# A change to a kernel

A Trainium2 kernel in Tile for eight cores. Each change is traced through the code before it is run; then its result is given, and at the end why.

## The inputs

From the reference program:

~~~python
kernel_name = 'mk_macaron_d1_jaxref_r8_72aaf0'
_drawn_inputs = setup_float32
def setup_float32(seed: int=0):
    np.random.seed(seed)
    _w = jnp.asarray
    def _L0_attn_setup():
        import jax, jax.numpy as jnp
        import numpy as np
        N_HEADS = 16
        ROPE_BASE = 10000.0
        def _rope(x):
            B, L, H, Dh = x.shape
            half = Dh // 2
            inv_freq = 1.0 / ROPE_BASE ** (jnp.arange(0, half, dtype=jnp.float32) / half)
            ang = jnp.arange(L, dtype=jnp.float32)[:, None] * inv_freq[None, :]
            cos = jnp.concatenate([jnp.cos(ang), jnp.cos(ang)], axis=-1).astype(x.dtype)
            sin = jnp.concatenate([jnp.sin(ang), jnp.sin(ang)], axis=-1).astype(x.dtype)
            cos = cos[None, :, None, :]
            sin = sin[None, :, None, :]
            x1, x2 = (x[..., :half], x[..., half:])
            rot = jnp.concatenate([-x2, x1], axis=-1)
            return x * cos + rot * sin
        key = jax.random.key(0)
        k1, k2, k3 = jax.random.split(key, 3)
        B, L, D = (2, 256, 128)
        x = jax.random.normal(k1, (B, L, D), dtype=jnp.float32)
        w_qkv = jax.random.normal(k2, (3 * D, D), dtype=jnp.float32) * D ** (-0.5)
        w_out = jax.random.normal(k3, (D, D), dtype=jnp.float32) * D ** (-0.5)
        return {'x': x, 'w_qkv': w_qkv, 'w_out': w_out}
    _L0_attn_in = _L0_attn_setup()
    def _L0_ffn_setup():
        import jax, jax.numpy as jnp
        import numpy as np
        B, S, D, E, F = (2, 256, 128, 14, 256)
        key = jax.random.key(0)
        k = jax.random.split(key, 4)
        h = jax.random.normal(k[0], (B, S, D), dtype=jnp.float32)
        router_w = jax.random.normal(k[1], (D, E), dtype=jnp.float32) * 0.02
        w1 = jax.random.uniform(k[2], (E, D, F), dtype=jnp.float32, minval=-1.0, maxval=1.0) * float(np.sqrt(6.0 / D))
        w2 = jax.random.uniform(k[3], (E, F, D), dtype=jnp.float32, minval=-1.0, maxval=1.0) * float(np.sqrt(6.0 / F))
        b1 = jnp.zeros((E, F), dtype=jnp.float32)
        b2 = jnp.zeros((E, D), dtype=jnp.float32)
        return {'h': h, 'router_w': router_w, 'w1': w1, 'b1': b1, 'w2': w2, 'b2': b2}
    _L0_ffn_in = _L0_ffn_setup()
    _d = {'L0_attn_x': _L0_attn_in['x'], 'L0_attn_w_qkv': _L0_attn_in['w_qkv'], 'L0_attn_w_out': _L0_attn_in['w_out'], 'L0_ffn_router_w': _L0_ffn_in['router_w'], 'L0_ffn_w1': _L0_ffn_in['w1'], 'L0_ffn_b1': _L0_ffn_in['b1'], 'L0_ffn_w2': _L0_ffn_in['w2'], 'L0_ffn_b2': _L0_ffn_in['b2']}
    _x0 = _d['L0_attn_x']
    _d['L0_attn_x'] = jax.random.normal(jax.random.fold_in(jax.random.key(0), 1), (4, 1024, 128), dtype=_x0.dtype)
    del _x0
    return _d
def setup_float32(seed=0):
    import zlib
    import numpy as np
    out = dict(_drawn_inputs(seed))
    spreads = {'L0_ffn_b1': (0.0, 0.711), 'L0_ffn_b2': (0.0, 0.684)}
    factors = {}
    for name, (base, spread) in spreads.items():
        noise = np.random.default_rng([zlib.crc32(name.encode()), seed]).standard_normal(out[name].shape)
        drawn = base * np.exp(spread * noise) if base else spread * noise
        out[name] = jnp.asarray(drawn.astype(out[name].dtype))
    for name, factor in factors.items():
        out[name] = (out[name] * factor).astype(out[name].dtype)
    return out
def setup_inputs():
    return {k: jnp.asarray(v).astype(jnp.bfloat16) for k, v in setup_float32(0).items()}
~~~

## The kernel

This version passes the check below.

~~~python
from functools import partial
import numpy as np
import ml_dtypes
import concourse.tile as tile
from concourse import mybir
import concourse.bass as bass
from concourse.libnrt import (
    PhysicalAddress,
    get_dma_mask_from_physical,
    logical_to_physical_core_id,
)
BF = mybir.dt.bfloat16
F32 = mybir.dt.float32
U32 = mybir.dt.uint32
AF = mybir.ActivationFunctionType
OP = mybir.AluOpType
ENG = mybir.EngineType
NE = 14
SCALE = 8.0 ** -0.5
SAFE = 64.0
def input_shard_spec():
    return {"L0_attn_x": (("core_a", "core_b"), "hbm", None)}
def _tables():
    p = np.arange(128)
    d = p % 8
    inv = 1.0 / 10000.0 ** (np.arange(4, dtype=np.float32) / 4.0)
    ang = np.arange(1024, dtype=np.float32)[:, None] * inv[None, :].astype(np.float32)
    perm = (4 * np.arange(128)[None, :] + np.arange(4)[:, None]).reshape(-1)
    perm = np.concatenate([perm, 512 + perm])
    c, s = np.cos(ang)[perm], np.sin(ang)[perm]
    cos = c[:, d % 4].T
    sin = s[:, d % 4].T
    tab = np.zeros((2, 128, 1024), np.float32)
    for h in range(2):
        tab[h, :, :512] = cos[:, h * 512 : h * 512 + 512]
        tab[h, :, 512:] = sin[:, h * 512 : h * 512 + 512]
    cf = np.zeros((128, 176), np.float32)
    cf[:, :14] = np.arange(14)[None, :]
    cf[:, 160:] = p[:, None] // 8 == np.arange(16)[None, :]
    cf[:, 18:22] = -0.5
    cf[:, 22] = np.e
    cf[:, 32:160] = np.eye(128)
    cb = np.eye(128).astype(np.float32)
    sel = np.zeros((NE, NE, 128), np.float32)
    for e in range(NE):
        sel[e, e, :] = 1.0
    bf = ml_dtypes.bfloat16
    blk = p[:, None] // 8 == p[None, :] // 8
    blob = np.concatenate([cf.view(bf), cb.astype(bf), blk.astype(bf)], axis=1)
    return tab.astype(bf), blob, sel.astype(bf)
def kernel(tc, ins, outs):
    nc = tc.nc
    x_in, out = ins["L0_attn_x"], outs[0]
    tab_np, cb_np, sel_np = _tables()
    tab_d = nc.inline_tensor(tab_np, name="rope_tab")
    cb_d = nc.inline_tensor(cb_np, name="const_bf16")
    sel_d = nc.inline_tensor(sel_np, name="const_sel")
    pid = nc.sync.partition_id()
    with (
        tc.sbuf_pool(name="const", bufs=1) as cp,
        tc.sbuf_pool(name="work", bufs=2) as wp,
        tc.sbuf_pool(name="probs", bufs=8) as prp,
        tc.psum_pool(name="ps", bufs=1) as pp,
    ):
        x0 = cp.tile([128, 4, 128], BF, name="x0")
        nc.sync.dma_start(out=x0[:], in_=x_in[0].rearrange("(p t) d -> p t d", t=4))
        cblob = cp.tile([128, 608], BF, name="cblob")
        nc.scalar.dma_start(out=cblob[:], in_=cb_d[:, :])
        w1 = cp.tile([128, NE, 256], BF, name="w1")
        nc.sync.dma_start(out=w1[:], in_=ins["L0_ffn_w1"][:, :, :].rearrange("e d f -> d e f"))
        rw = cp.tile([128, NE], BF, name="rw")
        nc.scalar.dma_start(out=rw[:], in_=ins["L0_ffn_router_w"][:, :])
        sel = cp.tile([NE, NE, 128], BF, name="sel")
        nc.scalar.dma_start(out=sel[:], in_=sel_d[:, :, :])
        bias = cp.tile([NE, 384], BF, name="bias")
        wq = cp.tile([128, 4, 128], BF, name="wq")
        nc.scalar.dma_start(
            out=wq[:, :3], in_=ins["L0_attn_w_qkv"][:, :].rearrange("(c p) d -> p c d", p=128)
        )
        nc.scalar.dma_start(out=wq[:, 3], in_=ins["L0_attn_w_out"][:, :])
        w2 = cp.tile([128, NE, 2, 128], BF, name="w2")
        nc.sync.dma_start(
            out=w2[:], in_=ins["L0_ffn_w2"][:, :, :].rearrange("e (p c) d -> p e c d", c=2)
        )
        tab = cp.tile([128, 1024], BF, name="tab")
        nc.sync.dma_start(
            out=tab[:], in_=tab_d[bass.ds(pid % 2, 1), :, :].rearrange("o p f -> p (o f)")
        )
        cf = cblob[:, :352].bitcast(F32)
        ident = cblob[:, 352:480]
        blk = cblob[:, 480:]
        identf = cf[:, 32:160]
        iota = cf[:, :NE]
        neghalf = cf[:, 18:22]
        w1v = w1[:].rearrange("d e (f c) -> d e c f", c=2)
        b1v = bias[:, :256].rearrange("e (f c) -> e c f", c=2)
        b2v = bias[:, 256:]
        warm = cp.tile([128, 512], BF, name="warm")
        nc.vector.memset(warm[:], 0.0)
        def keep_warm(k, tag="acc"):
            pz = pp.tile([128, 512], F32, tag=tag, name="pz")
            for _ in range(k):
                nc.tensor.matmul(pz[:], warm[:, :128], warm[:], start=True, stop=True)
        vaug = cp.tile([128, 8, 4, 4, 32], BF, name="vaug")
        vflat = vaug[:].rearrange("p k i (w jj) c -> p k (i w) jj c", jj=2)
        nc.gpsimd.memset(vaug[:, :4], 0.0)
        nc.vector.memset(vaug[:, 4:], 0.0)
        nc.gpsimd.dma_start(out=bias[:, :256], in_=ins["L0_ffn_b1"][:, :])
        nc.gpsimd.dma_start(out=bias[:, 256:], in_=ins["L0_ffn_b2"][:, :])
        wT = cp.tile([128, 6, 128], BF, name="wT")
        def prep_weights():
            pw = pp.tile([128, 4, 128], BF, tag="o", name="pw")
            for c in range(4):
                nc.tensor.transpose(pw[:, c], wq[:, c], ident)
            nc.scalar.copy(wT[:, :4], pw[:])
            for c in range(2):
                src = wT[:, c].rearrange("p (h t u) -> p h t u", t=2, u=4)
                dst = wT[:, 4 + c].rearrange("p (h t u) -> p h t u", t=2, u=4)
                nc.gpsimd.tensor_scalar(dst[:, :, 0], src[:, :, 1], -1.0, 1.0, op0=OP.mult, op1=OP.mult)
                nc.gpsimd.tensor_copy(dst[:, :, 1], src[:, :, 0])
        relaxed = [False]
        busy = set()
        def layernorm(xs, T):
            st = wp.tile([128, T, 6], F32, tag=f"st{T}", name="st")
            mv = wp.tile([128, T, 2], F32, tag=f"mv{T}", name="mv")
            for t in range(T):
                nc.vector.bn_stats(st[:, t], xs[:, t])
            for t in range(T):
                nc.vector.bn_aggr(mv[:, t], st[:, t])
            ve = wp.tile([128, T], F32, tag=f"ve{T}", name="ve")
            nc.vector.tensor_scalar(ve[:], mv[:, :, 1], 1e-5, None, op0=OP.add)
            rs = wp.tile([128, T], F32, tag=f"rs{T}", name="rs")
            nc.gpsimd.tensor_tensor(rs[:], ve[:], neghalf[:, :T], op=OP.pow)
            yield
            if relaxed[0]:
                yield
            h = wp.tile([128, T, 128], BF, tag=f"h{T}", name="h")
            for t in range(T):
                nc.vector.tensor_scalar(
                    h[:, t], xs[:, t], mv[:, t, 0:1], rs[:, t : t + 1], op0=OP.subtract, op1=OP.mult
                )
            return h
        def transposed(h, T, key):
            ps = pp.tile([128, T, 128], BF, tag="m", name="psT")
            for t in range(T):
                nc.tensor.transpose(ps[:, t], h[:, t], ident)
            hT = wp.tile([128, T * 128], BF, tag=f"hT{key}", name="hT", bufs=4)
            nc.vector.tensor_copy(hT[:], ps[:].rearrange("p t n -> p (t n)"))
            return hT
        def front(xs, T, use_act):
            n = T * 128
            h = yield from layernorm(xs, T)
            yield
            hT = transposed(h, T, f"f{T}")
            yield
            lg = pp.tile([128, T, 16], F32, tag="m", name="lg")
            for t in range(T):
                nc.tensor.matmul(lg[:, t, :NE], hT[:, t * 128 : t * 128 + 128], rw[:], start=True, stop=True)
            ls = wp.tile([128, T, NE], F32, tag=f"ls{T}", name="ls")
            nc.vector.tensor_copy(ls[:], lg[:, :, :NE])
            mx = wp.tile([128, T, 8], F32, tag=f"mx{T}", name="mx")
            ix = wp.tile([128, T, 8], U32, tag=f"ix{T}", name="ix")
            oh = wp.tile([128, T, NE], BF, tag=f"oh{T}", name="oh")
            for t in range(T):
                nc.vector.max(mx[:, t], ls[:, t])
            for t in range(T):
                nc.vector.max_index(ix[:, t], mx[:, t], ls[:, t])
            ixf = wp.tile([128, T], F32, tag=f"ixf{T}", name="ixf")
            nc.vector.tensor_copy(ixf[:], ix[:, :, 0])
            for t in range(T):
                nc.vector.tensor_scalar(oh[:, t], iota, ixf[:, t : t + 1], None, op0=OP.is_equal)
            yield
            if relaxed[0]:
                yield
            po = pp.tile([NE, n], BF, tag="m", name="po")
            for t in range(T):
                nc.tensor.transpose(po[:, t * 128 : t * 128 + 128], oh[:, t], ident)
            ohT = wp.tile([NE, n], BF, tag=f"ohT{T}", name="ohT", bufs=4)
            nc.vector.tensor_copy(ohT[:], po[:])
            yield
            sh = wp.tile([128, T, NE], F32, tag=f"sh{T}", name="sh")
            nc.gpsimd.tensor_tensor(
                sh[:], ls[:], mx[:, :, 0:1].to_broadcast([128, T, NE]), op=OP.subtract
            )
            ex = wp.tile([128, T, NE], F32, tag=f"ex{T}", name="ex", bufs=4)
            if use_act:
                nc.scalar.activation(ex[:], sh[:], AF.Exp)
            else:
                nc.gpsimd.tensor_tensor(
                    ex[:], cf[:, 22:23].unsqueeze(1).to_broadcast([128, T, NE]), sh[:], op=OP.pow
                )
            return hT[:], ohT[:], ex
        def gate(ex, T):
            sm = wp.tile([128, T], F32, tag=f"sm{T}", name="sm")
            nc.vector.reduce_sum(sm[:], ex[:], axis=mybir.AxisListType.X)
            gw = wp.tile([128, T], F32, tag=f"gw{T}", name="gw")
            nc.vector.reciprocal(gw[:], sm[:])
            nc.vector.tensor_scalar(gw[:], gw[:], 0.5, None, op0=OP.mult)
            return gw
        def masks_by_dma(M, ohT, T):
            n = T * 128
            dr = tc.dram_tile([NE, n], BF)
            nc.sync.dma_start(out=dr[:, :], in_=ohT)
            nc.sync.dma_start(out=M, in_=dr.unsqueeze(0).to_broadcast([128, NE, n]))
        def hidden(T, tag):
            busy.add(tag)
            return pp.tile([128, 2, T * 128], F32, tag=tag, name="hid")
        def masks(T):
            return wp.tile([128, NE, T * 128], BF, tag=f"M{T}", name="M")
        def moe_up(T, hT, ohT, M, hid, per, lead=2, by_pe=False, pool=0):
            n = T * 128
            xm = wp.tile([128, NE, n], BF, tag=f"xm{T}", name="xm")
            chunks = [range(e0, min(e0 + per, NE)) for e0 in range(0, NE, per)]
            def prepare(es):
                ee = slice(es[0], es[-1] + 1)
                if by_pe:
                    pm = pp.tile([128, per, n], F32, tag="S", name="pm", bufs=2)
                    for e in es:
                        nc.tensor.matmul(pm[:, e - es[0]], sel[:, e], ohT, start=True, stop=True)
                    nc.scalar.copy(M[:, ee], pm[:, : len(es)])
                eng = nc.gpsimd if es[0] < pool * per else nc.vector
                eng.tensor_tensor(
                    xm[:, ee], M[:, ee], hT.unsqueeze(1).to_broadcast([128, len(es), n]), op=OP.mult
                )
            def up(es):
                for e in es:
                    for c in range(2):
                        nc.tensor.matmul(
                            hid[:, c], w1v[:, e, c], xm[:, e], start=(e == 0 and c == 0), stop=False,
                            skip_group_check=True,
                        )
            for k in range(min(lead, len(chunks))):
                prepare(chunks[k])
            for k in range(len(chunks)):
                yield 1
                if k + lead < len(chunks):
                    prepare(chunks[k + lead])
                up(chunks[k])
            yield
            for c in range(2):
                nc.tensor.matmul(hid[:, c], b1v[:, c], ohT, start=False, stop=(c == 1), skip_group_check=True)
        def first_up(hT, ohT, M, hid, between):
            xm = wp.tile([128, NE, 256], BF, tag="xm2", name="xm")
            cuts = [0, 2, 4, 8, 12, 14]
            def mask(k):
                e0, e1 = cuts[k], cuts[k + 1]
                pm = pp.tile([128, 4, 256], F32, tag="S", name="pm", bufs=2)
                for e in range(e0, e1):
                    nc.tensor.matmul(pm[:, e - e0], sel[:, e], ohT, start=True, stop=True)
                nc.scalar.copy(M[:, e0:e1], pm[:, : e1 - e0])
            def mul(k):
                ee = slice(cuts[k], cuts[k + 1])
                nc.vector.tensor_tensor(
                    xm[:, ee], M[:, ee], hT.unsqueeze(1).to_broadcast([128, cuts[k + 1] - cuts[k], 256]), op=OP.mult
                )
            def up(k):
                for e in range(cuts[k], cuts[k + 1]):
                    for c in range(2):
                        nc.tensor.matmul(
                            hid[:, c], w1v[:, e, c], xm[:, e], start=(e == 0 and c == 0), stop=False,
                            skip_group_check=True,
                        )
            mask(0)
            mask(1)
            mul(0)
            keep_warm(3)
            between()
            mask(2)
            keep_warm(1)
            up(0)
            mul(1)
            mask(3)
            up(1)
            mul(2)
            mask(4)
            up(2)
            mul(3)
            mul(4)
            up(3)
            up(4)
            for c in range(2):
                nc.tensor.matmul(hid[:, c], b1v[:, c], ohT, start=False, stop=(c == 1), skip_group_check=True)
        def moe_gelu(hid, T):
            g = wp.tile([128, 2, T * 128], BF, tag=f"g{T}", name="g")
            nc.scalar.activation(g[:], hid[:], AF.Gelu)
            busy.discard("hid")
            return g
        def moe_down(xs, T, res, ohTs, exs, M, g, on_act, pool=()):
            n = T * 128
            per = T // len(ohTs)
            def bias2():
                for u, ohT in enumerate(ohTs):
                    s = slice(u * per * 128, (u + 1) * per * 128)
                    a = (ohT, b2v) if T == 1 else (b2v, ohT)
                    nc.tensor.matmul(po2[:, s], *a, start=False, stop=True, skip_group_check=True)
            def gates():
                gs = [gate(ex, per) for ex in exs]
                return [gs[t // per][:, t % per : t % per + 1] for t in range(T)]
            gm = wp.tile([128, NE, 2, n], BF, tag=f"gm{T}", name="gm")
            po2 = pp.tile([128, n], F32, tag="o", name="po2")
            busy.add("o")
            step = 2 if T == 2 else 4
            chunks = [range(e0, min(e0 + step, NE)) for e0 in range(0, NE, step)]
            def masked(es):
                ee, ne = slice(es[0], es[-1] + 1), len(es)
                eng = nc.gpsimd if es[0] // step in pool else nc.vector
                eng.tensor_tensor(
                    gm[:, ee],
                    M[:, ee].unsqueeze(2).to_broadcast([128, ne, 2, n]),
                    g[:].unsqueeze(1).to_broadcast([128, ne, 2, n]),
                    op=OP.mult,
                )
            for k in sorted({0, *pool}):
                masked(chunks[k])
            for k, es in enumerate(chunks):
                yield 1
                if k + 1 < len(chunks) and k + 1 not in pool:
                    masked(chunks[k + 1])
                for e in es:
                    for c in range(2):
                        first = e == 0 and c == 0
                        if T == 1:
                            nc.tensor.matmul(po2[:], gm[:, e, c], w2[:, e, c], start=first, stop=False, skip_group_check=True)
                        else:
                            nc.tensor.matmul(po2[:], w2[:, e, c], gm[:, e, c], start=first, stop=False, skip_group_check=True)
            gw = gates()
            bias2()
            if T == 1:
                nc.vector.scalar_tensor_tensor(
                    res[:, 0], po2[:], gw[0], xs[:, 0], op0=OP.mult, op1=OP.add
                )
                busy.discard("o")
                return
            yield
            oT = wp.tile([128, n], BF, tag=f"oT{T}", name="oT")
            if on_act:
                nc.scalar.copy(oT[:], po2[:])
            else:
                nc.vector.tensor_copy(oT[:], po2[:])
            busy.discard("o")
            yield
            pb = pp.tile([128, T, 128], BF, tag="m", name="pb")
            for t in range(T):
                nc.tensor.transpose(pb[:, t], oT[:, t * 128 : t * 128 + 128], ident)
            for t in range(T):
                nc.vector.scalar_tensor_tensor(
                    res[:, t], pb[:, t], gw[t], xs[:, t], op0=OP.mult, op1=OP.add
                )
        def run(g):
            while True:
                try:
                    next(g)
                except StopIteration as s:
                    return s.value
        x1 = cp.tile([128, 4, 128], F32, name="x1")
        qm = cp.tile([128, 16, 512], BF, name="qm")
        kvo = [cp.tile([128, 512], BF, name=f"kvo{g}") for g in range(2)]
        kvr = [cp.tile([128, 512], BF, name=f"kvr{g}") for g in range(2)]
        qs = {}
        def qkv(g):
            ts = slice(2 * g, 2 * g + 2)
            h2 = yield from layernorm(x1[:, ts], 2)
            yield
            hT = transposed(h2, 2, "a")
            yield
            tags = [dict(tag="S", bufs=2)] * 2 if g == 0 else [dict(tag="hid"), dict(tag="o")]
            pq = pp.tile([128, 2, 256], F32, name="pq", **tags[0])
            pr = pp.tile([128, 2, 256], F32, name="pr", **tags[1])
            for rot, t in ((4, pr), (0, pq)):
                for c in range(2):
                    nc.tensor.matmul(t[:, c], wT[:, (1 - c) + rot], hT[:], start=True, stop=True)
            pv = pp.tile([128, 2, 128], F32, tag="m", name="pv")
            for t in range(2):
                nc.tensor.matmul(pv[:, t], hT[:, t * 128 : t * 128 + 128], wT[:, 2], start=True, stop=True)
            rot = pr
            if g == 0:
                rot = wp.tile([128, 2, 256], BF, tag="rot", name="rot", bufs=1)
                nc.scalar.copy(rot[:], pr[:])
            nc.scalar.copy(kvo[g][:, 256:], pv[:].rearrange("p t d -> p (t d)"))
            yield
            s = slice(g * 256, g * 256 + 256)
            cos, sin = tab[:, s], tab[:, 512 + g * 256 : 768 + g * 256]
            a = wp.tile([128, 2, 256], BF, tag="ra", name="ra")
            b = wp.tile([128, 2, 256], BF, tag="rb", name="rb")
            nc.vector.tensor_tensor(a[:], pq[:], cos.unsqueeze(1).to_broadcast([128, 2, 256]), op=OP.mult)
            nc.vector.tensor_tensor(b[:], rot[:], sin.unsqueeze(1).to_broadcast([128, 2, 256]), op=OP.mult)
            nc.vector.tensor_tensor(kvo[g][:, :256], a[:, 0], b[:, 0], op=OP.add)
            q = wp.tile([128, 256], BF, tag="q", name="q")
            nc.vector.tensor_tensor(q[:], a[:, 1], b[:, 1], op=OP.add)
            qs[g] = q
            def separate(j):
                for h in range(j, 16, 4):
                    nc.vector.tensor_scalar(qm[:, h, s], q[:], cf[:, 160 + h : 161 + h], None, op0=OP.mult)
            separate(0)
            expand_v(kvo[g], 2 * g)
            exchange(g)
            expand_v(kvr[g], 2 * g + 1)
            for j in range(1, 4):
                yield
                separate(j)
        def expand_v(src, slot):
            v = src[:, 256:].rearrange("p (t iw jj d) -> p t iw jj d", t=2, iw=8, jj=2)
            for jj in range(2):
                nc.gpsimd.tensor_copy(
                    vflat[:, 2 * slot : 2 * slot + 2, :, jj, 16 * jj : 16 * jj + 8], v[:, :, :, jj]
                )
        def phys(logical):
            return PhysicalAddress.from_phys(logical_to_physical_core_id(logical))
        def hop(arm, rank):
            base = arm.logical - arm.logical % 8
            dst = phys(base + rank)
            return dst, get_dma_mask_from_physical(arm.pa.phys, dst.phys)
        def exchange(g):
            with tc.collective(
                replica_groups=[list(range(8))], shared_outs=[kvr[g][:]], sems=1, stream=f"x{g}"
            ) as cc:
                (rs,) = cc.sems
                for arm in tc.SwitchCoreId([ENG.Pool], n=128):
                    dst, mask = hop(arm, arm.logical % 8 ^ 1)
                    cc.remote_dma(
                        kvr[g][:], kvo[g][:], remote_sem=rs, pid=dst.pnc, routing_id=dst.rid,
                        dma_engine_mask=mask,
                    )
                    cc.wait_inc(rs, mask.bit_count(), acquire=[kvr[g][:]])
        def both(main, side):
            side = list(side)
            for _ in main:
                for g in list(side):
                    try:
                        next(g)
                    except StopIteration:
                        side.remove(g)
            return side
        def alternate(*gens):
            both(gens[0], gens[1:])
            for g in gens[1:]:
                run(g)
        class Result:
            def __init__(self, g):
                self.g, self.v = g, None
            def __iter__(self):
                self.v = yield from self.g
        def dummy(func):
            d = wp.tile([128, 1], F32, tag="dummy", name="dummy")
            nc.scalar.activation(d[:], cf[:, 22:23], func)
        order = tc.manual_schedule(engines={ENG.PE, ENG.Activation, ENG.DVE})
        order.__enter__()
        ts = [slice(0, 2), slice(2, 4)]
        dummy(AF.Gelu)
        keep_warm(9)
        fr = [Result(front(x0[:, ts[g]], 2, False)) for g in range(2)]
        f0, f1 = (iter(f) for f in fr)
        next(f0)
        next(f1)
        for jj in range(2):
            nc.vector.memset(vflat[:, :, :, jj, 16 * jj + 8 : 16 * jj + 9], 1.0)
        next(f0)
        next(f0)
        keep_warm(3)
        next(f1)
        next(f0)
        keep_warm(1)
        next(f1)
        keep_warm(2)
        next(f0)
        run(f0)
        hT0, ohT0, ex0 = fr[0].v
        M0, M1 = masks(2), masks(2)
        hid0 = hidden(2, "hid")
        keep_warm(2)
        next(f1)
        def between():
            next(f1)
            run(f1)
            masks_by_dma(M1[:], fr[1].v[1], 2)
        first_up(hT0, ohT0, M0, hid0, between)
        hT1, ohT1, ex1 = fr[1].v
        g0 = moe_gelu(hid0, 2)
        prep_weights()
        d0 = moe_down(x0[:, ts[0]], 2, x1[:, ts[0]], [ohT0], [ex0], M0, g0, True, pool=(6,))
        next(d0)
        hid1 = hidden(2, "acc")
        i1 = moe_up(2, hT1, ohT1, M1[:], hid1, 2, lead=3, pool=3)
        next(i1)
        for _ in range(8):
            next(d0)
        first = qkv(0)
        next(i1)
        run(d0)
        next(first)
        for _ in range(3):
            next(i1)
        next(first)
        run(i1)
        g1 = moe_gelu(hid1, 2)
        next(first)
        def second():
            yield from moe_down(x0[:, ts[1]], 2, x1[:, ts[1]], [ohT1], [ex1], M1, g1, False, pool=(5, 6))
            yield from qkv(1)
        sec = second()
        next(sec)
        next(first)
        dummy(AF.Exp)
        keep_warm(6)
        next(first)
        x2 = cp.tile([128, 4, 128], F32, name="x2")
        xo = cp.tile([128, 4, 128], BF, name="xo")
        kts = []
        for g in range(2):
            for src in (kvo[g], kvr[g]):
                kts += [src[:, :128], src[:, 128:256]]
        side = []
        crowded = [False]
        latest = [None]
        def attention():
            pend = []
            accs = {}
            for t0, T, keys, key_acc, off, done in phases:
                QB = T * 128
                nk = 512 // QB
                qs = slice(t0 * 128, t0 * 128 + QB)
                for k0 in range(keys[0], keys[1], nk):
                    for j in range(4):
                        pts = []
                        for ih in range(2):
                            sp = pp.tile([128, 2, nk, QB], F32, tag="S", name="sp", bufs=2)
                            for kk in range(nk):
                                for i2 in range(2):
                                    i = ih * 2 + i2
                                    r = slice(32 * i, 32 * i + 32) if crowded[0] else slice(0, 128)
                                    nc.tensor.matmul(
                                        sp[:, i2, kk], kts[k0 + kk][r], qm[r, 4 * i + j, qs],
                                        start=True, stop=True,
                                    )
                            pt = prp.tile([128, 2, nk, QB], BF, tag="pt", name="pt")
                            latest[0] = nc.scalar.activation(pt[:], sp[:], AF.Exp, scale=SCALE)
                            pts.append(pt)
                            if ih == 0:
                                yield
                        if len(pend) == 2 or not crowded[0]:
                            while pend:
                                pend.pop(0)()
                        fresh = key_acc not in accs
                        if fresh:
                            accs[key_acc] = pp.tile([128, 2, QB], F32, tag="acc", name="acc")
                        a = accs[key_acc][:, :, off : off + QB]
                        end = done if k0 + nk == keys[1] and j == 3 else None
                        pend.append(partial(weigh, a, pts, k0, j, nk, fresh, t0, T, end))
                        yield
            for p in pend:
                p()
        def weigh(acc, pts, k0, j, nk, fresh, t0, T, done):
            for kk in range(nk):
                for i in range(4):
                    r = slice(32 * i, 32 * i + 32)
                    nc.tensor.matmul(
                        acc[r, j // 2], vaug[:, k0 + kk, i, j], pts[i // 2][:, i % 2, kk],
                        start=fresh and kk == 0, stop=done is not None and kk == nk - 1,
                        skip_group_check=True,
                    )
            if done is not None:
                of = wp.tile([128, 2, T * 128], F32, tag=f"of{T}", name="of")
                nc.vector.tensor_copy(of[:], acc)
                side.append(chain(normalise(of, t0, T), done))
        def normalise(of, t0, T):
            yield
            while not settled:
                yield
            pt_ = pp.tile([128, T, 2, 128], F32, tag="m", name="ptT")
            for t in range(T):
                for w in range(2):
                    nc.tensor.transpose(pt_[:, t, w], of[:, w, t * 128 : t * 128 + 128], identf)
            rc = wp.tile([128, T, 2, 8], F32, tag=f"rc{T}", name="rc")
            nc.vector.reciprocal(rc[:], pt_[:].rearrange("p t w (h c) -> p t w h c", c=16)[:, :, :, :, 8])
            ot = wp.tile([128, T, 128], BF, tag=f"ot{T}", name="ot")
            for t in range(T):
                pt5 = pt_[:, t].rearrange("p w (i jj c) -> p w i jj c", i=4, jj=2)
                o5 = ot[:, t].rearrange("p (i w jj d) -> p i w jj d", i=4, w=2, jj=2)
                rc5 = rc[:, t].rearrange("p w (i jj) -> p w i jj", jj=2)
                for w in range(2):
                    nc.vector.tensor_tensor(
                        o5[:, :, w], pt5[:, w, :, :, :8],
                        rc5[:, w].unsqueeze(3).to_broadcast([128, 4, 2, 8]), op=OP.mult,
                    )
            yield
            pa = pp.tile([128, T, 128], BF, tag="m", name="pa")
            for t in range(T):
                nc.tensor.transpose(pa[:, t], ot[:, t], ident)
            at = wp.tile([128, T, 128], BF, tag=f"at{T}", name="at")
            nc.vector.tensor_copy(at[:], pa[:])
            yield
            pj = pp.tile([128, T, 128], F32, tag="m", name="pj")
            for t in range(T):
                nc.tensor.matmul(pj[:, t], at[:, t], wT[:, 3], start=True, stop=True)
            nc.vector.tensor_tensor(x2[:, t0 : t0 + T], pj[:], x1[:, t0 : t0 + T], op=OP.add)
            nc.vector.copy_predicated(
                x2[:, t0], unsafe[:].to_broadcast([128, 128]), x2s[:, t0]
            )
        class Early:
            M = hid = None
            left = 2
            ohTs, exs = [None, None], [None, None]
            def tile(self, t):
                hT, ohT, ex = yield from front(x2[:, t : t + 1], 1, True)
                self.ohTs[t], self.exs[t] = ohT, ex
                if self.M is None:
                    self.M, self.hid = masks(2), hidden(2, "hid")
                s = slice(t * 128, t * 128 + 128)
                masks_by_dma(self.M[:, :, s], ohT, 1)
                for _ in range(5):
                    yield
                yield from moe_up(1, hT, ohT, self.M[:, :, s], self.hid[:, :, s], 4)
                self.left -= 1
                if t == 0:
                    return
                yield
                while self.left:
                    yield
                g = moe_gelu(self.hid, 2)
                keep_warm(8, "o")
                yield
                yield from moe_down(x2[:, 0:2], 2, xo[:, 0:2], self.ohTs, self.exs, self.M, g, False)
                yield
                gather(0)
        bound = cp.tile([128, 6], F32, name="bound")
        unsafe = cp.tile([128, 1], U32, name="unsafe")
        x2s = cp.tile([128, 4, 128], F32, name="x2s")
        ones = cp.tile([128, 128], BF, name="ones")
        nc.gpsimd.memset(x2s[:], 0.0)
        nc.gpsimd.memset(ones[:], 1.0)
        def squares(*srcs):
            sq = wp.tile([128, 2, 256], BF, tag="sq", name="sq", bufs=3)
            for n, src in enumerate(srcs):
                nc.gpsimd.tensor_tensor(sq[:, n], src, src, op=OP.mult)
            return sq[:, : len(srcs)]
        def largest(sq, cols):
            n = sq.shape[1]
            ps = pp.tile([128, 2, 256], F32, tag="m", name="psn")
            mm = nc.tensor.matmul(
                ps[:, :n].rearrange("p n c -> p (n c)"), blk, sq.rearrange("p n c -> p (n c)"),
                start=True, stop=True,
            )
            return mm, nc.vector.reduce_max(cols, ps[:, :n], axis=mybir.AxisListType.X)
        def guard():
            while 0 not in qs:
                yield
            qk0 = squares(qs[0][:], kvo[0][:, :256])
            r0 = squares(kvr[0][:, :256])
            for _ in range(6):
                yield
            largest(qk0, bound[:, 0:2])
            yield
            largest(r0, bound[:, 2:3])
            while 1 not in qs:
                yield
            qk1 = squares(qs[1][:], kvo[1][:, :256])
            r1 = squares(kvr[1][:, :256])
            for _ in range(4):
                yield
            near = [*largest(qk1, bound[:, 3:5]), latest[0]]
            for eng, inst in zip((ENG.PE, ENG.DVE, ENG.Activation), near):
                with tc.issue_after(inst.ins):
                    tc.mark_branch_hint_location("exact", hint=0, engines=[eng])
            yield
            yield
            largest(r1, bound[:, 5:6])
            yield
            m = wp.tile([128, 2], F32, tag="m2", name="m2")
            nc.vector.tensor_tensor(m[:, 0:1], bound[:, 0:1], bound[:, 3:4], op=OP.max)
            nc.vector.tensor_tensor(m[:, 1:2], bound[:, 1:2], bound[:, 2:3], op=OP.max)
            for c in (4, 5):
                nc.vector.tensor_tensor(m[:, 1:2], m[:, 1:2], bound[:, c : c + 1], op=OP.max)
            nc.vector.tensor_tensor(m[:, 0:1], m[:, 0:1], m[:, 1:2], op=OP.mult)
            ok = wp.tile([128, 1], BF, tag="ok", name="ok")
            nc.vector.tensor_scalar(ok[:], m[:, 0:1], (SAFE / SCALE) ** 2, None, op0=OP.is_le)
            yield
            yield
            pc = pp.tile([128, 1], F32, tag="m", name="pc")
            nc.tensor.matmul(pc[:], ones[:], ok[:], start=True, stop=True)
            nc.vector.tensor_scalar(unsafe[:], pc[:], 127.5, None, op0=OP.is_lt)
            yield
            yield
            yield
            flag = nc.values_load(
                unsafe[0:1, 0:1], engines=[ENG.PE, ENG.Activation, ENG.DVE], min_val=0, max_val=1
            )
            yield
            with tc.If(flag, label="exact"):
                exact()
            settled.append(True)
        settled = []
        qmf = qm[:].rearrange("p h n -> p (h n)")
        def exact():
            sp = pp.tile([128, 4, 256], F32, tag="S", name="spx", bufs=2)
            pT = pp.tile([128, 8, 128], BF, tag="S", name="pTx", bufs=2)
            po = pp.tile([128, 64, 8], F32, tag="m", name="pox")
            pr = wp.tile([128, 8, 128], BF, tag="prx", name="prx", bufs=1)
            pc = wp.tile([128, 8, 128], BF, tag="pcx", name="pcx", bufs=1)
            vx = wp.tile([128, 8, 128], BF, tag="vx", name="vx", bufs=1)
            mx = wp.tile([128, 2], F32, tag="mxx", name="mxx", bufs=1)
            sums = wp.tile([128, 2, 64], F32, tag="sumx", name="sumx", bufs=1)
            o = wp.tile([128, 64, 8], BF, tag="ox", name="ox", bufs=1)
            at = wp.tile([128, 128], BF, tag="atx", name="atx", bufs=1)
            spf, prf = (a[:].rearrange("p n c -> p (n c)") for a in (sp, pr))
            vx4 = vx[:].rearrange("p k (a jj d) -> p k a jj d", jj=2, d=8)
            pof, of = (a[:].rearrange("p n c -> p (n c)") for a in (po, o))
            te, ve, ac = nc.tensor, nc.vector, nc.scalar
            with tc.tile_critical(sync_engine=ENG.DVE, name="exact"):
                sem = tc.alloc_semaphore("exact", fresh=True)
                done = 0
                def step(eng, base, *insts):
                    nonlocal done
                    eng.wait_ge(sem, base + done)
                    for inst in insts[:-1]:
                        inst()
                    insts[-1]().then_inc(sem, 1)
                    done += 1
                step(ve, 0, *[
                    partial(ve.tensor_copy, vx4[:, :, :, jj], vflat[:, :, :, jj, 16 * jj : 16 * jj + 8])
                    for jj in range(2)
                ])
                with nc.Fori(0, 64, 1, engines=[ENG.PE, ENG.Activation, ENG.DVE]) as i:
                    h, t = i % 16, i // 16
                    b = i * 7
                    step(te, b, *[
                        partial(
                            te.matmul, sp[:, k], qmf[:, bass.ds(h * 512 + t * 128, 128)], src[:, :256],
                            start=True, stop=True,
                        )
                        for k, src in enumerate((kvo[0], kvr[0], kvo[1], kvr[1]))
                    ])
                    step(ve, b, partial(ve.reduce_max, mx[:, 0:1], spf, axis=mybir.AxisListType.X))
                    step(ve, b, partial(ve.tensor_scalar, mx[:, 1:2], mx[:, 0:1], -SCALE, None, op0=OP.mult))
                    step(ac, b, partial(
                        ac.activation, prf, spf, AF.Exp, bias=mx[:, 1:2], scale=SCALE,
                        accum_out=sums[:, 0, bass.ds(i, 1)],
                    ))
                    step(te, b, *[partial(te.transpose, pT[:, k], pr[:, k], ident) for k in range(8)])
                    step(ve, b, partial(ve.tensor_copy, pc[:], pT[:]))
                    step(te, b, *[
                        partial(
                            te.matmul, pof[:, bass.ds(i * 8, 8)], pc[:, k], vx[:, k, bass.ds(h * 8, 8)],
                            start=k == 0, stop=k == 7,
                        )
                        for k in range(8)
                    ])
                done = 1 + 64 * 7
                step(ve, 0, partial(ve.reciprocal, sums[:, 1], sums[:, 0]))
                step(ve, 0, partial(
                    ve.tensor_tensor, o[:], po[:], sums[:, 1].unsqueeze(2).to_broadcast([128, 64, 8]), op=OP.mult
                ))
                for t in range(4):
                    step(te, 0, partial(te.transpose, pT[:, 0], of[:, t * 128 : t * 128 + 128], ident))
                    step(ve, 0, partial(ve.tensor_copy, at[:], pT[:, 0]))
                    step(te, 0, partial(te.matmul, sp[:, 0, :128], at[:], wT[:, 3], start=True, stop=True))
                    step(ve, 0, partial(ve.tensor_tensor, x2s[:, t], sp[:, 0, :128], x1[:, t], op=OP.add))
        early = Early()
        third = {}
        def third_up():
            hT, ohT, ex = yield from front(x2[:, 2:3], 1, True)
            M = masks(1)
            masks_by_dma(M[:], ohT, 1)
            for _ in range(5):
                yield
            hid = hidden(1, "hid")
            yield from moe_up(1, hT, ohT, M[:], hid, 4)
            third.update(hid=hid, M=M, ohT=ohT, ex=ex)
        def third_down():
            g = moe_gelu(third["hid"], 1)
            yield
            yield from moe_down(
                x2[:, 2:3], 1, xo[:, 2:3], [third["ohT"]], [third["ex"]], third["M"], g, False
            )
        def last():
            hT, ohT, ex = yield from front(x2[:, 3:4], 1, False)
            M, hid = masks(1), hidden(1, "acc")
            yield from moe_up(1, hT, ohT, M[:], hid, 8, by_pe=True)
            g = moe_gelu(hid, 1)
            yield
            yield from moe_down(x2[:, 3:4], 1, xo[:, 3:4], [ohT], [ex], M, g, False)
        def chain(*gens):
            for g in gens:
                yield from g
        allx = [cp.tile([128, 7, 256], BF, name=f"allx{p}") for p in range(2)]
        outv = out[:, :, :].rearrange("b (h p t) d -> p (b h) (t d)", h=2, t=4)
        def gather(p):
            xof = xo[:, 2 * p : 2 * p + 2].rearrange("p t d -> p (t d)")
            cols = slice(256 * p, 256 * p + 256)
            with tc.collective(
                replica_groups=[list(range(8))], shared_outs=[allx[p][:]], sems=1, stream=f"gather{p}"
            ) as cc:
                (rs,) = cc.sems
                for arm in tc.SwitchCoreId([ENG.Pool], n=128):
                    rank = arm.logical % 8
                    if rank != 0:
                        dst, mask = hop(arm, 0)
                        cc.remote_dma(
                            allx[p][:, rank - 1], xof, remote_sem=rs, pid=dst.pnc, routing_id=dst.rid,
                            dma_engine_mask=mask,
                        )
                    else:
                        cc.wait_entry_barrier(synchronizes=[])
                        base = arm.logical
                        tot = 0
                        for r in range(1, 8):
                            tot += get_dma_mask_from_physical(phys(base + r).phys, arm.pa.phys).bit_count()
                        cc.wait_inc(rs, tot, acquire=[allx[p][:]])
            if p == 0:
                nc.gpsimd.dma_start(out=outv[:, 0, cols], in_=xof)
                nc.gpsimd.dma_start(out=outv[:, 1:8, cols], in_=allx[p][:])
            else:
                nc.sync.dma_start(out=outv[:, 0, cols], in_=xof)
                nc.sync.dma_start(out=outv[:, 1:5, cols], in_=allx[p][:, :4])
                nc.scalar.dma_start(out=outv[:, 5:8, cols], in_=allx[p][:, 4:])
        relaxed[0] = True
        def blank():
            for p in range(2):
                nc.vector.memset(allx[p][:], 0.0)
                yield
        phases = [
            (0, 2, (0, 4), "a", 0, None),
            (0, 1, (4, 8), "a", 0, early.tile(0)),
            (1, 1, (4, 8), "a", 128, early.tile(1)),
            (2, 1, (0, 8), "b", 0, third_up()),
            (3, 1, (0, 8), "c", 0, last()),
        ]
        side += [first, sec, chain(guard(), blank())]
        weight = {}
        for _ in attention():
            total = 0
            for g in list(side):
                w = weight.get(id(g), 0)
                if total + w <= 1:
                    total += w
                    try:
                        weight[id(g)] = next(g) or 0
                    except StopIteration:
                        side.remove(g)
            crowded[0] = total >= 1
        relaxed[0] = False
        end = side.pop()
        alternate(end, chain(*side, third_down()))
        order.__exit__(None, None, None)
        gather(1)
~~~

## The check

Each version is built for the chip and then run in the instruction-level simulator with its race detector on. The run must end, and the outputs must be finite and agree with the reference within bounds. A version can fail by a data race, a semaphore race, a deadlock, NaN or inf, wrong values, a read of memory that it has not written, or a refusal by the build. The simulator fills memory that was never written with NaN and refuses most reads of bytes that still belong to an earlier tile. Tile gives a tile its slot at its first write; tiles of one tag take their slots in the order in which the code first writes them, while other ready work may be reordered; a deadlock over slots is found when the kernel is built.

## Change 1, to the kernel above

~~~diff
--- before.py
+++ after.py
@@ -285,7 +285,7 @@
             nc.scalar.activation(g[:], hid[:], AF.Gelu)
             busy.discard("hid")
             return g
-        def moe_down(xs, T, res, ohTs, exs, M, g, on_act, pool=()):
+        def moe_down(xs, T, res, ohTs, exs, M, g, on_act, pool=(), tag="o", bufs=1):
             n = T * 128
             per = T // len(ohTs)
             def bias2():
@@ -297,7 +297,7 @@
                 gs = [gate(ex, per) for ex in exs]
                 return [gs[t // per][:, t % per : t % per + 1] for t in range(T)]
             gm = wp.tile([128, NE, 2, n], BF, tag=f"gm{T}", name="gm")
-            po2 = pp.tile([128, n], F32, tag="o", name="po2")
+            po2 = pp.tile([128, n], F32, tag=tag, name="po2", bufs=bufs)
             busy.add("o")
             step = 2 if T == 2 else 4
             chunks = [range(e0, min(e0 + step, NE)) for e0 in range(0, NE, step)]
@@ -598,7 +598,6 @@
             )
         class Early:
             M = hid = None
-            left = 2
             ohTs, exs = [None, None], [None, None]
             def tile(self, t):
                 hT, ohT, ex = yield from front(x2[:, t : t + 1], 1, True)
@@ -610,18 +609,6 @@
                 for _ in range(5):
                     yield
                 yield from moe_up(1, hT, ohT, self.M[:, :, s], self.hid[:, :, s], 4)
-                self.left -= 1
-                if t == 0:
-                    return
-                yield
-                while self.left:
-                    yield
-                g = moe_gelu(self.hid, 2)
-                keep_warm(8, "o")
-                yield
-                yield from moe_down(x2[:, 0:2], 2, xo[:, 0:2], self.ohTs, self.exs, self.M, g, False)
-                yield
-                gather(0)
         bound = cp.tile([128, 6], F32, name="bound")
         unsafe = cp.tile([128, 1], U32, name="unsafe")
         x2s = cp.tile([128, 4, 128], F32, name="x2s")
@@ -762,14 +749,16 @@
             masks_by_dma(M[:], ohT, 1)
             for _ in range(5):
                 yield
-            hid = hidden(1, "hid")
+            hid = hidden(1, "o")
             yield from moe_up(1, hT, ohT, M[:], hid, 4)
             third.update(hid=hid, M=M, ohT=ohT, ex=ex)
-        def third_down():
-            g = moe_gelu(third["hid"], 1)
-            yield
+        def rest():
+            g = moe_gelu(early.hid, 2)
+            g3 = moe_gelu(third["hid"], 1)
+            yield
+            yield from moe_down(x2[:, 0:2], 2, xo[:, 0:2], early.ohTs, early.exs, early.M, g, False)
             yield from moe_down(
-                x2[:, 2:3], 1, xo[:, 2:3], [third["ohT"]], [third["ex"]], third["M"], g, False
+                x2[:, 2:3], 1, xo[:, 2:3], [third["ohT"]], [third["ex"]], third["M"], g3, False, tag="hid"
             )
         def last():
             hT, ohT, ex = yield from front(x2[:, 3:4], 1, False)
@@ -777,7 +766,7 @@
             yield from moe_up(1, hT, ohT, M[:], hid, 8, by_pe=True)
             g = moe_gelu(hid, 1)
             yield
-            yield from moe_down(x2[:, 3:4], 1, xo[:, 3:4], [ohT], [ex], M, g, False)
+            yield from moe_down(x2[:, 3:4], 1, xo[:, 3:4], [ohT], [ex], M, g, False, tag="S", bufs=2)
         def chain(*gens):
             for g in gens:
                 yield from g
@@ -839,6 +828,7 @@
             crowded[0] = total >= 1
         relaxed[0] = False
         end = side.pop()
-        alternate(end, chain(*side, third_down()))
+        alternate(end, chain(*side, rest()))
         order.__exit__(None, None, None)
+        gather(0)
         gather(1)
~~~

### Trace

1. The diff, hunk by hunk.
   - `moe_down` gains `tag="o", bufs=1`.
   - `po2` takes its PSUM tag and bufs from those parameters.
   - `Early.left` goes.
   - `Early.tile` ends after `moe_up`. The gelu, `keep_warm(8, "o")`, down projection and `gather(0)` leave it.
   - `third_up` puts its hidden in tag `o` instead of `hid`.
   - `third_down` becomes `rest()`: gelu of `early.hid`, gelu of the third hidden, a T=2 `moe_down` in `o`, then the third `moe_down` in `hid`.
   - `last()` puts `po2` in `S`, bufs 2.
   - The tail runs `rest()`, and `gather(0)` now follows `order.__exit__`.

2. PSUM space. `S` is two slots of 4 KiB (`[128, 2, nk, QB]` F32), so 4 banks. `acc`, `hid`, `o` and `m` take one bank each, 8 in all. A `po2` of 512 or 1024 bytes enlarges no slot, and its bufs match each tag's other uses (1, 1, 2). This closes.

3. Does tile 1's first matmul clear tile 0's bits? `early.hid` is `[128,2,256]` F32, one bank shared by both tiles, and each `moe_up` uses `start=(e == 0 and c == 0)`. The Trainium skill's PSUM page says such a matmul clears the bits of the whole bank, so tile 0 must finish first. This needs the side schedule.

4. The attention yields, A1 to A64, split into 16, 8, 8, 16 and 16 per phase. `sec` was advanced once before the loop. Its weighted steps make `crowded` true after A2 to A7, and it sets `qs[1]` at A14. `guard` does its second squares at A14, `near` at A18, the flag load at A26 and `settled` at A27, and `blank` ends at A29.

5. Tile 0's item joins `pend` before A24 and is flushed before A26, since nothing is crowded. Its yields number 3 in `normalise`, 2 in layernorm (relaxed), 1 after it, 1 after `transposed`, 2 after `oh`, 1 after `ohT` and 5 of delay, so yield 15 falls at A40. The weighted yields fall at A41 to A44, the last `up` at A45 and the bias matmul at A46. Tile 1 starts at A34, reaches its first weighted yield at A49 and first runs `up` at A50. Tile 0's group has closed by then. Step 3 closes.

6. Third starts when its item is flushed. It joins `pend` before A48, and the check stands before A50. The A49 sweep has total 0, because tile 1's weight was still 0 on entry, so `crowded` is false and the flush happens. Third is stepped A50 to A64, 15 steps, and stands at its last delay yield. Tile 1 ends at A54. The remaining `side` is third, then the chain with `last()`, which `side.pop()` takes.

7. Main steps of the tail, with `relaxed` false: `normalise` yields 3, layernorm 1, the rest of `front` 4, `moe_up` with `per=8` 2 weighted and 1 plain, one after gelu, and `moe_down` 4. That is 16 yields. The last chunk, `gates()` and the final vector op run in main step 17.

8. Side steps of the tail: third yields 4 weighted and 1 plain (steps 1 to 5). In step 6 it issues its bias matmuls and `rest()` issues both gelus. The T=2 `moe_down` yields its 7 chunks at steps 7 to 13. Step 14 runs `gates()`, step 15 copies `oT`, and step 16 writes `pb` and the residual ops and starts the third `moe_down`, whose remaining steps follow main's end.

9. Can `gw1` deadlock? `gate` allocates tag `gw1` with the pool's 2 bufs. The T=2 `moe_down` has `per = 1`, so step 14 takes both slots and holds them until the `scalar_tensor_tensor` ops of step 16. DVE is in `manual_schedule`, so a third `gw1` written between would wait on readers behind it. `last()` writes its gate in main step 17, after side step 16. The readers stand earlier, and the slot is released. It closes by one step. The third's own gate comes later still.

10. Other rings in `wp`. `ex1`, `ohT1` and `hTf1` have `bufs=4` and four users each (tiles 0, 1, third, last), so the late reads of `early.exs` and `early.ohTs` hold up no later tile. `g1`, `gm1` and `M1` have two users for two slots. `M2` has M0, M1 and `early.M`, and M0's readers are long past. `xm1`: third takes tile 0's slot, last takes tile 1's, and both are finished by A54.

11. PSUM slots in PE, ACT and DVE order.
    - `o`: `pr` of `qkv(1)` is read at A14. Third's hidden is first written at side step 2 and read by its gelu at step 6; the T=2 `po2` is first written at step 8.
    - `hid`: `early.hid` is read by the gelu at step 6; third's `po2` is first written after step 16.
    - `S`: `last()`'s `pm` tiles are copied by ACT in main step 9; its `po2` is first written in step 14.
    - `acc`: `of` copies accumulator "c" before `last()` writes its hidden.
    - `m`: each tile is read before the next yield.

    No first write stands ahead of the reader it needs.

12. Names and values. `rest()` reads `early.M`, `early.hid` and `third["hid"]` only when it runs, after `chain` has exhausted third. `exs` and `ohTs` give two entries, so `gw[t]` and `bias2` index correctly. `left` has no reader remaining. `xo[:, 0:2]`, `[:, 2:3]` and `[:, 3:4]` are all written once.

13. The gathers. Both `allx` buffers are cleared by A28. `gather(0)` reads `xo[:, 0:2]`, tracked by Tile, and has its own semaphore and stream. Of the data, ranks 1 to 7 only send and rank 0 only waits, so back-to-back gathers on Pool likely form no cycle. The output columns 0:256 and 256:512 are disjoint.

14. Nothing open remains. The riskiest new access is `last()`'s `gw1` write, closed by the residual `scalar_tensor_tensor` ops one step earlier on DVE. Its margin rests on the step count above. The forecast is a pass.

Verdict before the run: it passes the check (chance of passing: 85 in 100).

### Result

The version passed the check.

## Why change 1 passed

A near version deadlocked:

~~~text
concourse.bass_interp.DeadlockException: Deadlock detected!
Tile po2_2807 (needed by I-2815, InstMatmult from kernel.py::323) is waiting for a slot of tag 'o' of pool 'ps' (bufs=1); all of that tag's slots are held by po2_2716.
If the tiles on a line above must be live at the same time, raise bufs= for their tag or give some of them another tag.
Core 0, ins I-2816, InstMatmult from kernel.py::323 deadlocked waiting for instruction I-2815, InstMatmult from kernel.py::323 to start in instruction I-2816
Core 0, ins I-2817, InstMatmult from kernel.py::323 deadlocked waiting for instruction I-2816, InstMatmult from kernel.py::323 to start in instruction I-2817
[cut]
~~~

From that version to this one:

~~~diff
--- before.py
+++ after.py
@@ -286,5 +286,5 @@
             busy.discard("hid")
             return g
-        def moe_down(xs, T, res, ohTs, exs, M, g, on_act, pool=(), tag="o"):
+        def moe_down(xs, T, res, ohTs, exs, M, g, on_act, pool=(), tag="o", bufs=1):
             n = T * 128
             per = T // len(ohTs)
@@ -298,5 +298,5 @@
                 return [gs[t // per][:, t % per : t % per + 1] for t in range(T)]
             gm = wp.tile([128, NE, 2, n], BF, tag=f"gm{T}", name="gm")
-            po2 = pp.tile([128, n], F32, tag=tag, name="po2")
+            po2 = pp.tile([128, n], F32, tag=tag, name="po2", bufs=bufs)
             busy.add("o")
             step = 2 if T == 2 else 4
@@ -767,5 +767,5 @@
             g = moe_gelu(hid, 1)
             yield
-            yield from moe_down(x2[:, 3:4], 1, xo[:, 3:4], [ohT], [ex], M, g, False)
+            yield from moe_down(x2[:, 3:4], 1, xo[:, 3:4], [ohT], [ex], M, g, False, tag="S", bufs=2)
         def chain(*gens):
             for g in gens:
~~~

The place where this could most easily break is `last()`'s `po2`. In the tail, `alternate` runs each step of `last()` before the same-numbered step of `rest()`. `last()` first writes `po2` in main step 14. The T=2 `po2` of `rest()` holds the single `o` slot from side step 8. Its last chunk and `bias2()` matmuls come in side step 14, and the copy that reads it, `nc.vector.tensor_copy(oT[:], po2[:])`, comes in side step 15. PE is in `manual_schedule`, so it keeps the order of the code.

The near version called `moe_down` there without a tag, so `o` applied. The message says `po2_2807` waits for `o`, held by `po2_2716`. These are the `po2` of `last()` and the T=2 `po2` of `rest()`: counted from the hunk headers, the blocked matmul at kernel.py::323 is the T==1 branch, the third tile's `po2` uses `hid` in both versions, and the T=2 `po2` of `rest()` is the last tile first written in `o` before it. PE stood at `last()`'s matmul, with the matmuls that would let `po2_2716` be read queued behind it.

Here `tag="S", bufs=2` gives `last()` a slot whose `pm` tiles ACT copied in main step 9. The rule, that a slot is free only after its readers and that PE keeps code order, comes from the code and the message.

On a chip. No chip run of this version is shown, and a pass in the simulator leaves that open.

The trace in hindsight. Step 11 decided it: it places the first writes in `o` (step 8) and `S` (step 14) against their readers. The recounted numbers hold: 16 main yields, side steps 6 to 16, 64 attention yields, 8 banks. The final step calls the `gw1` write the riskiest, but the near run broke at `po2`'s PSUM slot, which step 11 closes without saying why `o` would fail.

Step 13 is false in "rank 0 only waits": `cc.wait_inc` declares the count and executes nothing. Rank 0's later reads and writes of `allx[p]` wait for that count. The pass settles the `gw1` margin: a deadlock over slots is found when the kernel is built.

To carry over. When two interleaved generators on a hand-ordered PE share a one-slot PSUM tag, check that the last matmul into the first tile, and the read that frees it, are emitted before the second tile's first write.
